# Small Pool memset into a new scratch column ahead of each softmax-sum DMA issued from the Pool queue

A Trainium2 kernel in raw Bass, reviewed for correctness before it was run.

## The reference

~~~python
import numpy as np
import jax
import jax.numpy as jnp
def _softmax(x, axis=-1):
    return jax.nn.softmax(x, axis=axis)
def _gelu(x):
    return jax.nn.gelu(x, approximate=True)
def _silu(x):
    return jax.nn.silu(x)
def _sigmoid(x):
    return jax.nn.sigmoid(x)
def _layernorm(x, axis=-1, eps=1e-05):
    m = jnp.mean(x, axis=axis, keepdims=True)
    v = jnp.var(x, axis=axis, keepdims=True)
    return (x - m) / jnp.sqrt(v + eps)
def _scatter_add(tgt, idx, src, axis=0):
    return tgt.at[idx].add(src)
def _segment_sum(src, seg, n):
    return jax.ops.segment_sum(src, seg, n)
kernel_name = 'mk_xattn_ffn_d2_seqx_r4_c0152f'
def setup_inputs(seed: int=0):
    np.random.seed(seed)
    _w = jnp.asarray
    def _rec_inputs():
        import jax
        import jax.numpy as jnp
        _rk = jax.random.key(seed)
        x = 7.22e-05 + 1 * jax.random.normal(jax.random.fold_in(_rk, 1), (32, 128, 1024), jnp.float32)
        _lenS = 128 - jax.random.randint(jax.random.fold_in(_rk, 7), (32,), 0, max(1, 128 // 4) + 1, jnp.int32)
        _lenS2 = 128 - jax.random.randint(jax.random.fold_in(_rk, 8), (32,), 0, max(1, 128 // 4) + 1, jnp.int32)
        _ctx_4096P = jax.random.normal(jax.random.fold_in(_rk, 11), (32, 16, 1024), jnp.float32)
        _ctx_4096c = jax.random.dirichlet(jax.random.fold_in(_rk, 511), 0.3 * jnp.ones((16,), jnp.float32), (32, 128))
        _ctx_4096t = jnp.einsum('bsk,bkd->bsd', _ctx_4096c, _ctx_4096P)
        _ctx_4096t = _ctx_4096t * jax.lax.rsqrt(jnp.mean(jnp.square(_ctx_4096t)) + 1e-12) * 0.953939
        ctx_4096 = 4.13588e-05 + 0.999923 * (_ctx_4096t + 0.3 * jax.random.normal(jax.random.fold_in(_rk, 611), (32, 128, 1024), jnp.float32))
        return (x, ctx_4096)
    x, ctx_4096 = _rec_inputs()
    def _L0_xattn_setup():
        import jax, jax.numpy as jnp
        import numpy as np
        B, C, T = (4, 128, 1024)
        DQK = 64
        key = jax.random.key(seed)
        ks = jax.random.split(key, 8)
        s = 1.0 / np.sqrt(C)
        return {'x': jax.random.normal(ks[0], (B, C, T), dtype=jnp.float32), 'init': jax.random.normal(ks[1], (B, C, T), dtype=jnp.float32), 'Wq': jax.random.normal(ks[2], (DQK, C), dtype=jnp.float32) * s, 'bq': jax.random.normal(ks[3], (DQK,), dtype=jnp.float32) * s, 'Wk': jax.random.normal(ks[4], (DQK, C), dtype=jnp.float32) * s, 'bk': jax.random.normal(ks[5], (DQK,), dtype=jnp.float32) * s, 'Wv': jax.random.normal(ks[6], (C, C), dtype=jnp.float32) * s, 'bv': jax.random.normal(ks[7], (C,), dtype=jnp.float32) * s}
    _L0_xattn_all = _L0_xattn_setup()
    _L0_xattn_in = {k: v for k, v in _L0_xattn_all.items() if k in ('Wq', 'bq', 'Wk', 'bk', 'Wv', 'bv')}
    del _L0_xattn_all
    def _L0_ffn_setup():
        import jax, jax.numpy as jnp
        import numpy as np
        @jax.custom_vjp
        def ste_sign(w):
            return jnp.sign(w)
        def _ste_fwd(w):
            return (jnp.sign(w), w)
        def _ste_bwd(w, g):
            mask = ((w > -1) & (w < 1)).astype(g.dtype)
            return (g * mask,)
        ste_sign.defvjp(_ste_fwd, _ste_bwd)
        key = jax.random.key(seed)
        k = jax.random.split(key, 6)
        B, S, H, O, E = (4, 512, 1024, 1024, 8)
        return {'x': jax.random.normal(k[0], (B, S, H), dtype=jnp.float32), 'weight': jax.random.normal(k[1], (O, H), dtype=jnp.float32) * 0.02, 'bias': jax.random.normal(k[2], (O,), dtype=jnp.float32) * 0.02, 'gate_w': jax.random.normal(k[3], (E, H), dtype=jnp.float32) * 0.02, 'in_channel_scale': jax.random.normal(k[4], (E, H), dtype=jnp.float32), 'out_channel_scale': jax.random.normal(k[5], (E, O), dtype=jnp.float32)}
    _L0_ffn_all = _L0_ffn_setup()
    _L0_ffn_in = {k: v for k, v in _L0_ffn_all.items() if k in ('weight', 'bias', 'gate_w', 'in_channel_scale', 'out_channel_scale')}
    del _L0_ffn_all
    def _L1_xattn_setup():
        import jax, jax.numpy as jnp
        import numpy as np
        TEXT_DIM = 1024
        FEATURE_DIM = 1024
        def _xavier_uniform(key, shape):
            fan_in, fan_out = (shape[1], shape[0])
            limit = float(np.sqrt(6.0 / (fan_in + fan_out)))
            return jax.random.uniform(key, shape, jnp.float32, -limit, limit)
        key = jax.random.key(seed)
        k1, k2, k3, k4 = jax.random.split(key, 4)
        text = jax.random.normal(k1, (8, 512, TEXT_DIM), jnp.float32)
        features = jax.random.normal(k2, (8, 144, FEATURE_DIM), jnp.float32)
        Wq = _xavier_uniform(k3, (FEATURE_DIM, TEXT_DIM))
        bq = jnp.zeros((FEATURE_DIM,), jnp.float32)
        Wk = _xavier_uniform(k4, (FEATURE_DIM, FEATURE_DIM))
        bk = jnp.zeros((FEATURE_DIM,), jnp.float32)
        return {'text': text, 'features': features, 'Wq': Wq, 'bq': bq, 'Wk': Wk, 'bk': bk}
    _L1_xattn_all = _L1_xattn_setup()
    _L1_xattn_in = {k: v for k, v in _L1_xattn_all.items() if k in ('Wq', 'bq', 'Wk', 'bk')}
    del _L1_xattn_all
    def _L1_ffn_setup():
        import jax, jax.numpy as jnp
        import numpy as np
        ALPHA = 32
        R = 16
        SCALING = ALPHA / R
        key = jax.random.key(seed)
        k1, k2, k3, k4 = jax.random.split(key, 4)
        B_, S, D = (4, 512, 1024)
        H, r, O = (8, R, 1024)
        x = jax.random.normal(k1, (B_, S, D), dtype=jnp.float32)
        A = jax.random.normal(k2, (H, r, D), dtype=jnp.float32) * 0.02
        Bm = jax.random.normal(k3, (H, O, r), dtype=jnp.float32) * 0.02
        Wr = jax.random.normal(k4, (H, D), dtype=jnp.float32) * 0.02
        br = jnp.zeros((H,), dtype=jnp.float32)
        return {'x': x, 'A': A, 'B': Bm, 'Wr': Wr, 'br': br}
    _L1_ffn_all = _L1_ffn_setup()
    _L1_ffn_in = {k: v for k, v in _L1_ffn_all.items() if k in ('A', 'B', 'Wr', 'br')}
    del _L1_ffn_all
    return {'x': x, 'ctx_4096': ctx_4096, 'L0_xattn_Wq': _L0_xattn_in['Wq'], 'L0_xattn_bq': _L0_xattn_in['bq'], 'L0_xattn_Wk': _L0_xattn_in['Wk'], 'L0_xattn_bk': _L0_xattn_in['bk'], 'L0_xattn_Wv': _L0_xattn_in['Wv'], 'L0_xattn_bv': _L0_xattn_in['bv'], 'L0_ffn_weight': _L0_ffn_in['weight'], 'L0_ffn_bias': _L0_ffn_in['bias'], 'L0_ffn_gate_w': _L0_ffn_in['gate_w'], 'L0_ffn_in_channel_scale': _L0_ffn_in['in_channel_scale'], 'L0_ffn_out_channel_scale': _L0_ffn_in['out_channel_scale'], 'L1_xattn_Wq': _L1_xattn_in['Wq'], 'L1_xattn_bq': _L1_xattn_in['bq'], 'L1_xattn_Wk': _L1_xattn_in['Wk'], 'L1_xattn_bk': _L1_xattn_in['bk'], 'L1_ffn_A': _L1_ffn_in['A'], 'L1_ffn_B': _L1_ffn_in['B'], 'L1_ffn_Wr': _L1_ffn_in['Wr'], 'L1_ffn_br': _L1_ffn_in['br']}
def reference(x, ctx_4096, L0_xattn_Wq, L0_xattn_bq, L0_xattn_Wk, L0_xattn_bk, L0_xattn_Wv, L0_xattn_bv, L0_ffn_weight, L0_ffn_bias, L0_ffn_gate_w, L0_ffn_in_channel_scale, L0_ffn_out_channel_scale, L1_xattn_Wq, L1_xattn_bq, L1_xattn_Wk, L1_xattn_bk, L1_ffn_A, L1_ffn_B, L1_ffn_Wr, L1_ffn_br):
    import jax
    import jax.numpy as jnp
    def _L0_xattn_ref(x, init, Wq, bq, Wk, bk, Wv, bv):
        import jax, jax.numpy as jnp
        import numpy as np
        B, C, T = (4, 128, 1024)
        DQK = 64
        q = jnp.einsum('dc,bct->btd', Wq, init) + bq
        k = jnp.einsum('dc,bct->bdt', Wk, init) + bk[None, :, None]
        R = jnp.einsum('btd,bds->bts', q, k)
        attention = jax.nn.softmax(R, axis=-1)
        v = jnp.einsum('oc,bct->bto', Wv, x) + bv
        out = jnp.einsum('bts,bsc->bct', attention, v)
        return out
    def _L0_ffn_ref(x, weight, bias, gate_w, in_channel_scale, out_channel_scale):
        import jax, jax.numpy as jnp
        import numpy as np
        @jax.custom_vjp
        def ste_sign(w):
            return jnp.sign(w)
        def _ste_fwd(w):
            return (jnp.sign(w), w)
        def _ste_bwd(w, g):
            mask = ((w > -1) & (w < 1)).astype(g.dtype)
            return (g * mask,)
        ste_sign.defvjp(_ste_fwd, _ste_bwd)
        B, S, H = x.shape
        xf = x.reshape(-1, H)
        router_logits = xf @ gate_w.T
        routing = jax.nn.softmax(router_logits.astype(jnp.float32), axis=1).astype(x.dtype)
        in_scale = routing @ in_channel_scale
        out_scale = routing @ out_channel_scale
        wb = ste_sign(weight)
        out = xf * in_scale @ wb.T * out_scale + bias
        return out.reshape(B, S, -1)
    def _L1_xattn_ref(text, features, Wq, bq, Wk, bk):
        import jax, jax.numpy as jnp
        import numpy as np
        TEXT_DIM = 1024
        FEATURE_DIM = 1024
        def _xavier_uniform(key, shape):
            fan_in, fan_out = (shape[1], shape[0])
            limit = float(np.sqrt(6.0 / (fan_in + fan_out)))
            return jax.random.uniform(key, shape, jnp.float32, -limit, limit)
        Q = jnp.einsum('btx,dx->btd', text, Wq) + bq
        K = jnp.einsum('bpx,dx->bpd', features, Wk) + bk
        scale = 1.0 / jnp.sqrt(jnp.asarray(K.shape[-1], K.dtype))
        scores = jnp.einsum('btd,bpd->btp', Q, K) * scale
        attn = jax.nn.softmax(scores, axis=-1)
        attended = jnp.einsum('btp,bpd->btd', attn, features)
        return attended
    def _L1_ffn_ref(x, A, B, Wr, br):
        import jax, jax.numpy as jnp
        import numpy as np
        ALPHA = 32
        R = 16
        SCALING = ALPHA / R
        H = A.shape[0]
        router_logits = jnp.einsum('bsd,hd->bsh', x, Wr) + br
        scores = H * jax.nn.softmax(router_logits, axis=-1)
        low = jnp.einsum('bsd,hrd->bshr', x, A)
        out = jnp.einsum('bshr,hor,bsh->bso', low, B, scores)
        return SCALING * out
    x = x + _L0_xattn_ref(_layernorm(x, axis=-1), ctx_4096, L0_xattn_Wq, L0_xattn_bq, L0_xattn_Wk, L0_xattn_bk, L0_xattn_Wv, L0_xattn_bv)
    x = x + _L0_ffn_ref(_layernorm(x, axis=-1), L0_ffn_weight, L0_ffn_bias, L0_ffn_gate_w, L0_ffn_in_channel_scale, L0_ffn_out_channel_scale)
    x = x + _L1_xattn_ref(_layernorm(x, axis=-1), ctx_4096, L1_xattn_Wq, L1_xattn_bq, L1_xattn_Wk, L1_xattn_bk)
    x = x + _L1_ffn_ref(_layernorm(x, axis=-1), L1_ffn_A, L1_ffn_B, L1_ffn_Wr, L1_ffn_br)
    return x
_drawn_inputs = setup_inputs
def setup_inputs(seed=0):
    import zlib
    import numpy as np
    out = dict(_drawn_inputs(seed))
    spreads = {'L1_xattn_bq': (0.0, 2.0), 'L1_xattn_bk': (0.0, 2.0), 'L1_ffn_br': (0.0, 2.0)}
    factors = {'L0_xattn_bk': 64.0, 'L0_xattn_bv': 3.514, 'L0_ffn_bias': 8.0}
    for name, (base, spread) in spreads.items():
        noise = np.random.default_rng([zlib.crc32(name.encode()), seed]).standard_normal(out[name].shape)
        drawn = base * np.exp(spread * noise) if base else spread * noise
        out[name] = jnp.asarray(drawn.astype(out[name].dtype))
    for name, factor in factors.items():
        out[name] = (out[name] * factor).astype(out[name].dtype)
    return out
~~~

## The kernel before

This version passed the check below.

Parts that the change does not touch are left out, as marked.

~~~python
from contextlib import ExitStack
import concourse.bass as bass
from concourse import mybir
F32 = mybir.dt.float32
F32R = mybir.dt.float32r
ALU = mybir.AluOpType
ACT = mybir.ActivationFunctionType
AX_X = mybir.AxisListType.X
P = 128
HALF = 512
EPS = 1e-5
class Steps:
    def __init__(self, sem, per):
        self.sem, self.per = sem, per
    def begin(self, b):
        self.base, self.n = b * self.per, 0
    def chain(self, engine, instruction):
        self.n += 1
        instruction.then_inc(self.sem, 1)
        engine.wait_ge(self.sem, self.base + self.n)
    def end(self):
        assert self.n == self.per, (self.n, self.per)
def build(nc, x, ctx_, wq0, bq0, wk0, bk0, wv0, bv0, w_ffn, b_ffn, gate, ics, ocs,
          wq1, bq1, wk1, bk1, a1, b1, wr1, br1, out):
    NB, S, D = x.shape
    DQK = wq0.shape[0]
    E = gate.shape[0]
    R = a1.shape[1]
    HR = E * R
    T = D // P
    SCALE1 = float(D) ** -0.5
    LORA = 2.0 * E
    TS = T // 2
    assert S == P and HR == P and 2 * DQK == P and D == 2 * HALF
    top = ExitStack()
    with top:
        def sb(name, shape, dt=F32, stack=top):
            return stack.enter_context(nc.sbuf_tensor(name, shape, dt))
        def sem(name, stack=top):
            return stack.enter_context(nc.semaphore(name))
# ... lines 41 to 69 left out
        with ExitStack() as tmp:
# ... lines 71 to 94 left out
            bank = [tmp.enter_context(nc.psum_tensor(f"setup{i}", [P, HALF], F32)) for i in range(8)]
# ... lines 96 to 124 left out
            with nc.Block() as block:
                @block.sync
                def _(sp):
# ... lines 128 to 133 left out
                    for n, ft in enumerate(f_order):
                        sp.dma_start(of_tile(ft, wk_nat_split, wk_nat_whole),
                                     wk1[:, ft * P:(ft + 1) * P].rearrange("(t p) f -> p t f", p=P)).then_inc(wk_in[n], 16)
                @block.gpsimd
                def _(pool):
                    nc.gpsimd.memset(ident[:, :], 0.0).then_inc(ident_made, 1)
                    pool.wait_ge(ident_made, 1)
                    nc.gpsimd.affine_select(out=ident[:, :], in_=ident[:, :], compare_op=ALU.not_equal, fill=1.0,
                                            base=0, pattern=[[-1, P]], channel_multiplier=1).then_inc(ident_made, 1)
                    nc.gpsimd.memset(ones[:, :], 1.0).then_inc(ones_made, 1)
                    nc.gpsimd.memset(minus_half[:, :], -0.5)
                @block.scalar
                def _(act):
# ... lines 147 to 219 left out
                        if kind == "small":
                            nc.vector.tensor_copy(wqkT[:, :], s[:, 0:P])
                            last = nc.vector.tensor_copy(wvT[:, :], s[:, P:2 * P])
                        elif kind == "gate":
                            nc.vector.tensor_copy(gateT[:, :, :], s[:, 0:T * 2 * E].rearrange("p (t e) -> p t e", t=T))
                            last = nc.vector.tensor_copy(
                                lowT[:, :, HR:HR + E], s[:, 0:T * 2 * E].rearrange("p (t e) -> p t e", t=T)[:, :, E:2 * E])
                        elif kind == "low":
                            last = nc.vector.tensor_copy(lowT[:, 4 * i:4 * i + 4, 0:HR],
                                                         s[:, :].rearrange("p (t e) -> p t e", t=4))
                        elif kind == "b":
                            cols = slice(i * HALF, (i + 1) * HALF)
                            nc.vector.tensor_copy(bT_hi[:, cols], s[:, :]).then_inc(b_hi_made, 1)
                            dve.wait_ge(b_hi_made, i + 1)
                            last = nc.vector.tensor_tensor(bT_lo[:, cols], s[:, :], bT_hi[:, cols].bitcast(F32), ALU.subtract)
                        elif kind == "bk_rows":
                            last = nc.vector.tensor_copy(bk_rows[:, i * HALF:(i + 1) * HALF], s[0:2, :])
                        elif kind == "bk_col":
                            nc.vector.tensor_copy(key_bias[:, :], s[:, 0:T])
                            last = nc.vector.tensor_copy(bqbk[:, :], s[:, T:T + 1])
                        elif kind == "m":
                            ft, cols = f_order[i // 2], slice((i % 2) * HALF, (i % 2 + 1) * HALF)
                            if ft < TS:
                                nc.vector.tensor_copy(m_hi[:, ft, cols], s[:, :]).then_inc(m_hi_made, 1)
                                dve.wait_ge(m_hi_made, 2 * ft + i % 2 + 1)
                                last = nc.vector.tensor_tensor(m_lo[:, ft, cols], s[:, :], m_hi[:, ft, cols].bitcast(F32), ALU.subtract)
                            else:
                                last = nc.vector.tensor_copy(m_whole[:, ft - TS, cols], s[:, :])
                        elif kind == "bq_rows":
                            last = nc.vector.tensor_copy(bq_rows[:, f_order[i] * P:(f_order[i] + 1) * P], s[0:2, 0:P])
                        else:
                            last = nc.vector.tensor_copy(query_bias[:, i * HALF:(i + 1) * HALF], s[:, :])
                        last.then_inc(copied, 1)
                        if kind == "b" and i == 1:
                            split_keys(0)
                            split_keys(1)
                        if kind == "bq_rows" and i + 2 < T:
                            split_keys(i + 2)
                @block.tensor
                def _(pe):
                    mm = nc.tensor.matmul
                    pe.wait_ge(ident_made, 2)
                    for n, (kind, i) in enumerate(groups):
                        if n >= 8:
                            by_act = groups[n - 8][0] == "sign"
                            pe.wait_ge(signed if by_act else copied,
                                       sum((g[0] == "sign") == by_act for g in groups[:n - 7]))
                        s = bank[n % 8]
                        if kind == "small":
                            pe.wait_ge(small_in, 9 * 16)
                            for j in range(2):
                                last = nc.tensor.transpose(s[:, j * P:(j + 1) * P], small[:, j, :], ident[:, :])
                        elif kind == "gate":
                            for t in range(T):
                                last = nc.tensor.transpose(s[:, t * 2 * E:(t + 1) * 2 * E], g_nat[:, t * P:(t + 1) * P],
                                                           ident[0:2 * E, 0:2 * E])
                        elif kind in ("low", "b"):
                            if kind == "low" and i == 0:
                                pe.wait_ge(low_in, 16 * (1 + E))
                            for j in range(4):
                                src = a_nat if kind == "low" else b_nat
                                last = nc.tensor.transpose(s[:, j * P:(j + 1) * P], src[:, 4 * i + j, :], ident[:, :])
                        elif kind == "sign":
                            if i % T == 0:
                                pe.wait_ge(wf_in[i // T], 16)
                            for j in range(4):
                                last = nc.tensor.transpose(s[:, j * P:(j + 1) * P],
                                                           (wf_first, wf_last)[i // T][:, j, (i % T) * P:(i % T + 1) * P], ident[:, :])
                        elif kind == "bk_rows":
                            if i == 0:
                                pe.wait_ge(bias_split, 6)
                                pe.wait_ge(wq_hi_made, T)
                                pe.wait_ge(wq_lo_made, T)
                            for t in range(T):
                                mm(s[0:2, :], bk_parts[:, t, :], wq_hi[:, t, i * HALF:(i + 1) * HALF], start=t == 0, stop=False)
                                last = mm(s[0:2, :], bk_first[:, t, :], wq_lo[:, t, i * HALF:(i + 1) * HALF], start=False, stop=t == T - 1)
                        elif kind == "bk_col":
                            pe.wait_ge(ones_made, 1)
                            pe.wait_ge(copied, sum(g[0] != "sign" for g in groups[:n]))
                            for j in range(T):
                                mm(s[:, j:j + 1], bk_rows[:, j * P:(j + 1) * P], ones[0:2, 0:1], start=True, stop=True)
                            for t in range(T):
                                last = mm(s[:, T:T + 1], bq1_col[:, t:t + 1].to_broadcast([P, P]), bk1_col[:, t:t + 1],
                                          start=t == 0, stop=t == T - 1)
                        elif kind == "m":
                            k, cols = i // 2, slice((i % 2) * HALF, (i % 2 + 1) * HALF)
                            lo = of_tile(f_order[k], wk_lo_split, wk_lo_whole)
                            if i % 2 == 0:
                                pe.wait_ge(wq_hi_made, T)
                                pe.wait_ge(wq_lo_made, T)
                                pe.wait_ge(wk_hi_made, k + 1)
                                pe.wait_ge(wk_lo_made, k + 1)
                            for t in range(T):
                                mm(s[:, :], wk_hi[k % 2][:, t, :], wq_hi[:, t, cols], start=t == 0, stop=False)
                                mm(s[:, :], wk_hi[k % 2][:, t, :], wq_lo[:, t, cols], start=False, stop=False)
                                last = mm(s[:, :], lo[:, t, :], wq_hi[:, t, cols], start=False, stop=t == T - 1)
                        elif kind == "bq_rows":
                            lo = of_tile(f_order[i], wk_lo_split, wk_lo_whole)
                            pe.wait_ge(bias_split, 6)
                            for t in range(T):
                                mm(s[0:2, 0:P], bq_parts[:, t, :], wk_hi[i % 2][:, t, :], start=t == 0, stop=False)
                                last = mm(s[0:2, 0:P], bq_first[:, t, :], lo[:, t, :], start=False, stop=t == T - 1)
                        else:
                            pe.wait_ge(copied, sum(g[0] != "sign" for g in groups[:n - i]))
                            last = mm(s[:, :], ones[0:2, 0:1].to_broadcast([2, P]), bq_rows[:, i * HALF:(i + 1) * HALF],
                                      start=True, stop=True)
                        last.then_inc(filled, 1)
        with ExitStack() as shared_memory:
            c_in = sb("c_in", [P, D], F32, shared_memory)
            xn = sb("xn", [P, D], F32, shared_memory)
        y_hi = sb("y_hi", [P, T, P], F32R)
        y_lo = sb("y_lo", [P, T, P], F32R)
        v_hi = sb("v_hi", [P, T, P], F32R)
        v_lo = sb("v_lo", [P, T, P], F32R)
        q_hl = sb("q_hl", [P, D], F32R)
        q_m = sb("q_m", [P, D], F32R)
        k_hh = sb("k_hh", [P, D], F32R)
        k_l1 = sb("k_l1", [P, D], F32R)
        cT_hi = sb("cT_hi", [P, TS, P], F32R)
        cT_lo = sb("cT_lo", [P, TS, P], F32R)
        cT_whole = sb("cT_whole", [P, T - TS, P])
        neg_max = sb("neg_max", [P, T])
        prob = [sb(f"prob{i}", [P, D]) for i in range(2)]
        p_hi = [sb(f"p_hi{i}", [P, D], F32R) for i in range(2)]
        p_lo = [sb(f"p_lo{i}", [P, D], F32R) for i in range(2)]
        p_sum = sb("p_sum", [P, D])
        x1 = sb("x1", [P, D])
        kw = x1
        kwT = sb("kwT", [P, T, P])
        den_inv = sb("den_inv", [P, T])
        den_rows = prob[0]
        unread = prob[1]
        res = sb("res", [P, D])
        xnT = sb("xnT", [P, T, P])
        oscale = sb("oscale", [P, D])
        c_val = sb("c_val", [P, D])
        stat = [sb(f"stat{i}", [P, 12]) for i in range(4)]
        mean_var = [sb(f"mean_var{i}", [P, 2]) for i in range(4)]
        neg_mean = [sb(f"neg_mean{i}", [P, 1]) for i in range(4)]
        var_eps = [sb(f"var_eps{i}", [P, 1]) for i in range(4)]
        rstd = [sb(f"rstd{i}", [P, 1]) for i in range(4)]
        shift = [sb(f"shift{i}", [P, 1]) for i in range(4)]
        logit = sb("logit", [P, E])
        r_max = [sb(f"r_max{i}", [P, 1]) for i in range(3)]
        r_bias = sb("r_bias", [P, 1])
        r_exp = [sb(f"r_exp{i}", [P, E]) for i in range(2)]
        r_sum = [sb(f"r_sum{i}", [P, 1]) for i in range(3)]
        r_inv = [sb(f"r_inv{i}", [P, 1]) for i in range(3)]
        route = sb("route", [P, E])
        route1 = sb("route1", [P, E])
        route3 = sb("route3", [P, 96], F32R)
        route3T = sb("route3T", [96, P], F32R)
        key_sum = sb("key_sum", [P, 1])
        key_col = sb("key_col", [P, 1])
        xn_1 = xn_3 = p_sum
        xn_2 = oscale
        result = oscale
        attn = sb("attn", [P, P])
        attnT = sb("attnT", [P, P])
        low = sb("low", [P, HR])
        lowT_hi = sb("lowT_hi", [P, P], F32R)
        lowT_lo = sb("lowT_lo", [P, P], F32R)
        def psum(name, shape):
            return top.enter_context(nc.psum_tensor(name, shape, F32))
        scores = [psum(f"scores{i}", [P, D]) for i in range(2)]
        acc = psum("acc", [P, D])
        shared = [psum(f"shared{i}", [P, HALF]) for i in range(2)]
        const_made = sem("const_made")
        c_loaded = sem("c_loaded")
        xn_loaded = sem("xn_loaded")
        x1_loaded = sem("x1_loaded")
        val_loaded = sem("val_loaded")
        stored = sem("stored")
        var_ready = [sem(f"var_ready{i}") for i in range(4)]
        shift_ready = [sem(f"shift_ready{i}") for i in range(4)]
        normed = [sem(f"normed{i}") for i in range(4)]
        cT_done = sem("cT_done")
        qk_done = sem("qk_done")
        doubled = sem("doubled")
        v_done = sem("v_done")
        maxscores_done = sem("maxscores_done")
        kw_done = sem("kw_done")
        max_turned = sem("max_turned")
        scores_done = sem("scores_done")
        pv_done = sem("pv_done")
        den_done = sem("den_done")
        den_turned = sem("den_turned")
        kwT_done = sem("kwT_done")
        xnT_done = [None] + [sem(f"xnT_done{i}") for i in (1, 2, 3)]
        route_done = sem("route_done")
        routeT_done = sem("routeT_done")
        iscale_done = sem("iscale_done")
        oscale_done = sem("oscale_done")
        ffn_done = sem("ffn_done")
        sc1_done = sem("sc1_done")
        attnT_done = sem("attnT_done")
        att_done = sem("att_done")
        low_done = sem("low_done")
        lowT_done = sem("lowT_done")
        out_done = sem("out_done")
        cT_hi_ready = sem("cT_hi_ready")
        cT_lo_ready = sem("cT_lo_ready")
        cT_whole_ready = sem("cT_whole_ready")
        k_hi_ready = sem("k_hi_ready")
        q_hi_ready = sem("q_hi_ready")
        q_ready = sem("q_ready")
        k_ready = sem("k_ready")
        v_hi_ready = sem("v_hi_ready")
        v_ready = sem("v_ready")
        row_max = sem("row_max")
        kw_ready = sem("kw_ready")
        max_ready = sem("max_ready")
        exp_ready = sem("exp_ready")
        p_hi_ready = sem("p_hi_ready")
        p_lo_ready = sem("p_lo_ready")
        p_summed = sem("p_summed")
        den_inv_ready = sem("den_inv_ready")
        den_rows_ready = sem("den_rows_ready")
        x1_ready = sem("x1_ready")
        kwT_ready = sem("kwT_ready")
        key_col_ready = sem("key_col_ready")
        xnT_a_ready = [None] + [sem(f"xnT_a_ready{i}") for i in (1, 2, 3)]
        xnT_b_ready = [None] + [sem(f"xnT_b_ready{i}") for i in (1, 2, 3)]
        biased = sem("biased")
        r_max_ready = sem("r_max_ready")
        r_exp_ready = sem("r_exp_ready")
        route_ready = sem("route_ready")
        routeT_ready = sem("routeT_ready")
        y_ready = sem("y_ready")
        y_hi_ready = sem("y_hi_ready")
        y_lo_ready = sem("y_lo_ready")
        oscale_ready = sem("oscale_ready")
        x2_ready = sem("x2_ready")
        s_max_ready = sem("s_max_ready")
        attn_ready = sem("attn_ready")
        attnT_ready = sem("attnT_ready")
        x3_ready = sem("x3_ready")
        l_max_ready = sem("l_max_ready")
        l_exp_ready = sem("l_exp_ready")
        low_ready = sem("low_ready")
        lowT_hi_ready = sem("lowT_hi_ready")
        lowT_lo_ready = sem("lowT_lo_ready")
        out_ready = sem("out_ready")
        dve_prepare = Steps(sem("dve_prepare"), 2)
        dve_attend = Steps(sem("dve_attend"), 4)
        dve_chain = Steps(sem("dve_chain"), 14)
        pool_norm = [Steps(sem(f"pool_norm{i}"), 1) for i in range(4)]
        act_chain = Steps(sem("act_chain"), 1)
        KW_UNITS = (4, 5, 7, 8, 11, 12, 13, 14, 16)
        def half(h):
            return slice(h * HALF, (h + 1) * HALF)
        def tile4(buf, h):
            return buf[:, 4 * h:4 * h + 4, :].rearrange("p t c -> p (t c)")
        def nth(per, b, n):
            if isinstance(b, int):
                return max(0, per * min(b, NB - 1) + n)
            return b * per + n
        def iterations(engine, body):
            for k in range(3):
                body(k, True, k >= 1, k >= 2)
            with engine.Fori(3, NB) as k:
                body(k, True, True, True)
            body(NB, False, True, True)
            body(NB + 1, False, False, True)
        with nc.Block() as block:
            @block.sync
            def _(sp):
                def body(k, prepare, attend, chain):
                    b, a, c = k, k - 1, k - 2
                    if chain:
                        sp.wait_ge(att_done, nth(2, c - 1, 2))
                        sp.dma_start(c_val[:, :], ctx_[c]).then_inc(val_loaded, 16)
                    if prepare:
                        sp.wait_ge(ffn_done, nth(2, c, 2))
                        sp.wait_ge(cT_done, nth(2, b - 1, 2))
                        sp.dma_start(c_in[:, :], ctx_[b]).then_inc(c_loaded, 16)
                        sp.wait_ge(v_done, nth(2, b - 1, 2))
                        sp.dma_start(xn[:, :], x[b]).then_inc(xn_loaded, 16)
                    if attend:
                        sp.wait_ge(kwT_done, nth(2, a, 2))
                        sp.dma_start(x1[:, :], x[a]).then_inc(x1_loaded, 16)
                    if prepare:
                        sp.wait_ge(q_hi_ready, nth(2, b, 2))
                        sp.dma_start(q_m[DQK:P, :].bitcast(F32), q_hl[0:DQK, :].bitcast(F32)).then_inc(doubled, 16)
                        sp.wait_ge(k_hi_ready, nth(2, b, 2))
                        sp.dma_start(k_hh[0:DQK, :].bitcast(F32), k_hh[DQK:P, :].bitcast(F32)).then_inc(doubled, 16)
                    if chain:
                        sp.wait_ge(out_ready, nth(2, c, 2))
                        sp.dma_start(out[c], result[:, :]).then_inc(stored, 16)
                iterations(sp, body)
                sp.wait_ge(stored, 16 * NB)
            @block.gpsimd
            def _(pool):
                def norm_scale(i, b):
                    pool.wait_ge(var_ready[i], nth(1, b, 1))
                    pool.wait_ge(normed[i], nth(1, b - 1, 1))
                    pool_norm[i].begin(b)
                    pool_norm[i].chain(pool, nc.gpsimd.tensor_tensor(rstd[i][:, :], var_eps[i][:, :], minus_half[:, :], ALU.pow))
                    nc.gpsimd.tensor_tensor(shift[i][:, :], neg_mean[i][:, :], rstd[i][:, :], ALU.mult).then_inc(shift_ready[i], 1)
                    pool_norm[i].end()
                def body(k, prepare, attend, chain):
                    b, a, c = k, k - 1, k - 2
                    if chain:
                        pool.wait_ge(x1_ready, nth(2, c, 2))
                        pool.wait_ge(out_ready, nth(2, c - 1, 2))
                        nc.gpsimd.tensor_tensor(res[:, :], x1[:, :], bias_rows[:, :], ALU.add).then_inc(biased, 1)
                    for s in range(T):
                        if attend:
                            pool.wait_ge(exp_ready, nth(8, a, s + 1))
                            if s == 0:
                                pool.wait_ge(xnT_done[1], nth(2, c, 2))
                                pool.wait_ge(den_done, nth(1, a - 1, 1))
                                pool.dma_start(p_sum[:, :], prob[0][:, :]).then_inc(p_summed, 16)
                            else:
                                pool.wait_ge(p_summed, nth(128, a, 16 * s))
                                pool.dma_start(p_sum[:, :], prob[s % 2][:, :], accum_op=ALU.add).then_inc(p_summed, 16)
                        if chain and s == 2:
                            norm_scale(2, c)
                        if prepare and s == 4:
                            norm_scale(0, b)
                    if chain:
                        norm_scale(3, c)
                    if attend:
                        norm_scale(1, a)
                iterations(pool, body)
            @block.scalar
            def _(act):
                def normalize(i, b, to, src):
                    act.wait_ge(shift_ready[i], nth(1, b, 1))
                    nc.scalar.activation(to[:, :], src[:, :], ACT.Identity, bias=shift[i][:, :],
                                         scale=rstd[i][:, :]).then_inc(normed[i], 1)
                def transposed_half(i, c):
                    act.wait_ge(xnT_done[i], nth(2, c, 1))
                    nc.scalar.activation(tile4(xnT, 0), shared[0][:, :], ACT.Identity).then_inc(xnT_a_ready[i], 1)
                def body(k, prepare, attend, chain):
                    b, a, c = k, k - 1, k - 2
                    if chain:
                        act.wait_ge(xnT_done[3], nth(2, c - 1, 2))
                        normalize(1, c, xn_1, x1)
                        act.wait_ge(low_done, nth(1, c - 1, 1))
                        transposed_half(1, c)
                    if chain:
                        act.wait_ge(r_max_ready, nth(1, c, 1))
                        nc.scalar.activation(r_exp[0][:, :], shared[0][:, 0:E], ACT.Exp, bias=r_max[0][:, :],
                                             accum_out=r_sum[0][:, :]).then_inc(r_exp_ready, 1)
                        act.wait_ge(routeT_done, nth(1, c, 1))
                        act.wait_ge(oscale_done, nth(2, c - 1, 2))
                        nc.scalar.activation(route3T[:, :], shared[1][0:96, 0:P], ACT.Identity).then_inc(routeT_ready, 1)
                    if attend:
                        act.wait_ge(kw_done, nth(2, a, 1))
                        act.wait_ge(biased, nth(1, a - 1, 1))
                        nc.scalar.activation(kw[:, half(0)], acc[:, half(0)], ACT.Identity).then_inc(kw_ready, 1)
                    if chain:
                        for h in range(2):
                            act.wait_ge(y_ready, nth(2, c, h + 1))
                            act.wait_ge(ffn_done, nth(2, c - 1, 2))
                            nc.scalar.activation(tile4(y_hi, h), tile4(xnT, h), ACT.Identity).then_inc(y_hi_ready, 1)
                    if chain:
                        for h in range(2):
                            act.wait_ge(oscale_done, nth(2, c, h + 1))
                            act.wait_ge(stored, nth(16, c - 1, 16))
                            nc.scalar.activation(oscale[:, half(h)], shared[h][:, :], ACT.Identity).then_inc(oscale_ready, 1)
                    if attend:
                        act.wait_ge(kw_done, nth(2, a, 2))
                        nc.scalar.activation(kw[:, half(1)], acc[:, half(1)], ACT.Identity).then_inc(kw_ready, 1)
                    for s in range(T):
                        if chain and s == 1:
                            act.wait_ge(key_col_ready, nth(1, c, 1))
                        if attend:
                            act.wait_ge(scores_done, nth(8, a, s + 1))
                            act.wait_ge(p_lo_ready, nth(8, a, s - 1))
                            act.wait_ge(p_summed, nth(128, a, 16 * (s - 1)))
                            nc.scalar.activation(prob[s % 2][:, :], scores[s % 2][:, :], ACT.Exp).then_inc(exp_ready, 1)
                        if chain and s == 4:
                            act.wait_ge(y_lo_ready, nth(2, c, 2))
                            transposed_half(2, c)
                        if attend:
                            act.wait_ge(exp_ready, nth(8, a, s + 1))
                            act.wait_ge(pv_done, nth(8, a, s - 1))
                            nc.scalar.activation(p_hi[s % 2][:, :], prob[s % 2][:, :], ACT.Identity).then_inc(p_hi_ready, 1)
                        if chain and s == 3:
                            act.wait_ge(x2_ready, nth(2, c, 2))
                            normalize(2, c, xn_2, res)
                        if chain and s == 6:
                            act_chain.begin(c)
                            act.wait_ge(s_max_ready, nth(1, c, 1))
                            act_chain.chain(act, nc.scalar.activation(r_bias[:, :], r_max[1][:, :], ACT.Identity, scale=SCALE1))
                            act_chain.end()
                            act.wait_ge(attnT_done, nth(1, c - 1, 1))
                            nc.scalar.activation(attn[:, :], shared[0][:, 0:P], ACT.Exp, bias=r_bias[:, :], scale=SCALE1,
                                                 accum_out=r_sum[1][:, :]).then_inc(attn_ready, 1)
                        if prepare and s == 6:
                            normalize(0, b, xn, xn)
                        if chain and s == 6:
                            act.wait_ge(attnT_done, nth(1, c, 1))
                            act.wait_ge(att_done, nth(2, c - 1, 2))
                            nc.scalar.activation(attnT[:, :], shared[1][:, 0:P], ACT.Identity).then_inc(attnT_ready, 1)
                    if prepare:
                        for h in range(2):
                            act.wait_ge(qk_done, nth(2, b, h + 1))
                            nc.scalar.activation(q_hl[0:DQK, half(h)], scores[0][0:DQK, half(h)], ACT.Identity,
                                                 bias=bqk_col[0:DQK, :]).then_inc(q_hi_ready, 1)
                            nc.scalar.activation(k_hh[DQK:P, half(h)], scores[0][DQK:P, half(h)], ACT.Identity,
                                                 bias=bqk_col[DQK:P, :]).then_inc(k_hi_ready, 1)
                    if attend:
                        for h in range(2):
                            act.wait_ge(den_turned, nth(2, a, h + 1))
                            act.wait_ge(x1_ready, nth(2, a - 1, 2))
                            nc.scalar.activation(den_rows[:, half(h)], scores[1][:, half(h)], ACT.Identity).then_inc(den_rows_ready, 1)
                    if prepare:
                        act.wait_ge(cT_done, nth(2, b, 1))
                        act.wait_ge(kw_done, nth(2, b - 1, 2))
                        nc.scalar.activation(cT_hi[:, :, :].rearrange("p t c -> p (t c)"), shared[0][:, :],
                                             ACT.Identity).then_inc(cT_hi_ready, 1)
                    if chain:
                        act.wait_ge(den_done, nth(1, a, 1))
                        normalize(3, c, xn_3, res)
                    if prepare:
                        act.wait_ge(cT_done, nth(2, b, 2))
                        nc.scalar.activation(cT_whole[:, :, :].rearrange("p t c -> p (t c)"), shared[1][:, :],
                                             ACT.Identity).then_inc(cT_whole_ready, 1)
                    if chain:
                        act.wait_ge(sc1_done, nth(1, c, 1))
                        transposed_half(3, c)
                    if prepare:
                        act.wait_ge(v_done, nth(2, b, 1))
                        act.wait_ge(pv_done, nth(8, b - 1, 8))
                        nc.scalar.activation(tile4(v_hi, 0), scores[1][:, half(0)], ACT.Identity).then_inc(v_hi_ready, 1)
                        act.wait_ge(v_done, nth(2, b, 2))
                        nc.scalar.activation(tile4(v_hi, 1), scores[1][:, half(1)], ACT.Identity).then_inc(v_hi_ready, 1)
                    if chain:
                        act.wait_ge(l_max_ready, nth(1, c, 1))
                        nc.scalar.activation(r_exp[1][:, :], logit[:, :], ACT.Exp, bias=r_max[2][:, :],
                                             accum_out=r_sum[2][:, :]).then_inc(l_exp_ready, 1)
                        act.wait_ge(lowT_done, nth(1, c, 1))
                        act.wait_ge(out_done, nth(2, c - 1, 2))
                        nc.scalar.activation(lowT_hi[:, :], shared[1][:, 0:P], ACT.Identity).then_inc(lowT_hi_ready, 1)
                iterations(act, body)
            @block.vector
            def _(dve):
                nc.vector.memset(k_l1[0:DQK, :].bitcast(F32), 0.0).then_inc(const_made, 1)
                nc.vector.memset(q_m[0:DQK, :].bitcast(F32), 0.0).then_inc(const_made, 1)
                nc.vector.memset(route3[:, :].bitcast(F32), 0.0).then_inc(const_made, 1)
                dve.wait_ge(const_made, 3)
                nc.vector.memset(k_l1[0:T, :].bitcast(F32), 1.0).then_inc(const_made, 1)
                dve.wait_ge(const_made, 4)
                def statistics(steps, i, b, src):
                    dve.wait_ge(shift_ready[i], nth(1, b - 1, 1))
                    nc.vector.bn_stats(stat[i][:, 0:6], src[:, half(0)])
                    steps.chain(dve, nc.vector.bn_stats(stat[i][:, 6:12], src[:, half(1)]))
                    nc.vector.memset(var_eps[i][:, :], EPS)
                    steps.chain(dve, nc.vector.bn_aggr(mean_var[i][:, :], stat[i][:, :]))
                    nc.vector.tensor_scalar(neg_mean[i][:, :], mean_var[i][:, 0:1], -1.0, None, ALU.mult)
                    nc.vector.tensor_tensor(var_eps[i][:, :], mean_var[i][:, 1:2], var_eps[i][:, :], ALU.add).then_inc(var_ready[i], 1)
                def row_maximum(a, t):
                    dve.wait_ge(maxscores_done, nth(8, a, t + 1))
                    dve.wait_ge(max_turned, nth(1, a - 1, 1))
                    nc.vector.tensor_reduce(neg_max[:, t:t + 1], scores[t % 2][:, :], AX_X, ALU.max,
                                            negate=True).then_inc(row_max, 1)
                def transposed_half(i, c):
                    dve.wait_ge(xnT_done[i], nth(2, c, 2))
# ... lines 681 to 1072 left out
_INS = ['x', 'ctx_4096', 'L0_xattn_Wq', 'L0_xattn_bq', 'L0_xattn_Wk', 'L0_xattn_bk', 'L0_xattn_Wv', 'L0_xattn_bv',
        'L0_ffn_weight', 'L0_ffn_bias', 'L0_ffn_gate_w', 'L0_ffn_in_channel_scale', 'L0_ffn_out_channel_scale',
        'L1_xattn_Wq', 'L1_xattn_bq', 'L1_xattn_Wk', 'L1_xattn_bk', 'L1_ffn_A', 'L1_ffn_B', 'L1_ffn_Wr', 'L1_ffn_br']
def kernel(**inputs):
# ... lines 1077 to 1082 left out
    for name in _INS:
        a = np.ascontiguousarray(inputs[name])
        arrays[f"in_{name}"] = a
        args.append(nc.dram_tensor(f"in_{name}", a.shape, mybir.dt.from_np(a.dtype), kind="ExternalInput").ap())
    args.append(nc.dram_tensor("out_x", inputs["x"].shape, mybir.dt.float32, kind="ExternalOutput").ap())
# ... lines 1088 to 1090 left out
~~~

## The change

The eight probability tiles of an attention step are summed into `p_sum` by a copy DMA followed by seven accumulating DMAs, all issued from the Pool queue. The change adds a one-column scratch tile, `turn`, and has Pool clear it after the waits and immediately before each of those DMAs. The memset makes Pool take a turn as an ordinary engine instruction before it generates descriptors. No result reads `turn`, so the arithmetic is meant to stay the same.

~~~diff
--- before.py
+++ after.py
@@ -361,8 +361,9 @@
         shift = [sb(f"shift{i}", [P, 1]) for i in range(4)]
         logit = sb("logit", [P, E])
         r_max = [sb(f"r_max{i}", [P, 1]) for i in range(3)]
         r_bias = sb("r_bias", [P, 1])
+        turn = sb("turn", [P, 1])
         r_exp = [sb(f"r_exp{i}", [P, E]) for i in range(2)]
         r_sum = [sb(f"r_sum{i}", [P, 1]) for i in range(3)]
         r_inv = [sb(f"r_inv{i}", [P, 1]) for i in range(3)]
         route = sb("route", [P, E])
@@ -528,11 +529,13 @@
                             pool.wait_ge(exp_ready, nth(8, a, s + 1))
                             if s == 0:
                                 pool.wait_ge(xnT_done[1], nth(2, c, 2))
                                 pool.wait_ge(den_done, nth(1, a - 1, 1))
+                                nc.gpsimd.memset(turn[:, :], 0.0)
                                 pool.dma_start(p_sum[:, :], prob[0][:, :]).then_inc(p_summed, 16)
                             else:
                                 pool.wait_ge(p_summed, nth(128, a, 16 * s))
+                                nc.gpsimd.memset(turn[:, :], 0.0)
                                 pool.dma_start(p_sum[:, :], prob[s % 2][:, :], accum_op=ALU.add).then_inc(p_summed, 16)
                         if chain and s == 2:
                             norm_scale(2, c)
                         if prepare and s == 4:
~~~

## The check

The check is the build for the chip, then a run in the instruction-level simulator with its race detector on. The run must end, and the outputs must be finite and agree with the reference within bounds. The ways it can end:

A. it passes
B. a data race: two accesses to the same memory (SBUF, PSUM or DRAM) that nothing orders, a PSUM bank conflict among them
C. a semaphore race: a wait that different increments can meet, or an increment or clear that is not ordered with a wait and can change what the wait sees
D. deadlock or hang: instructions wait on each other for ever, whether the build finds the cycle, the simulator stops, or the run times out
E. NaN or inf turns up in an output or on the way
F. wrong values: finite, but they differ from the reference by more than the check allows
G. a read of memory that was never written or still holds another tile's data, or an access out of bounds
H. the build refuses the kernel: no space, an operand or instruction that the hardware rules do not allow, or a check of the builder such as low-precision accumulation
I. the chip stops the program with an error

## The review, before the run

The change touches one new tensor, `turn` ([P, 1], fp32), and two sites in the Pool body. Values, waits and increments elsewhere are unchanged.

**Semaphore counts.** The memsets carry no `then_inc`. `p_summed` still gains 16 per DMA and 128 per attend trip, which matches `nth(128, a, 16 * s)`. No count moves, and no new wait exists that could block.

**The DMA's own operands.** `wait_ge(exp_ready, nth(8, a, s + 1))` still precedes the read of `prob[s % 2]`. `wait_ge(p_summed, ...)` still precedes the next accumulate into `p_sum`. For s = 0, `xnT_done[1]` and `den_done` still guard the overwrite of `p_sum`. A memset between wait and DMA does not weaken these, since the waits stand in the same Pool stream ahead of both.

**Legality and space.** A Pool memset of fp32 SBUF has precedents in `ident`, `ones` and `minus_half`. The tile adds 4 bytes per partition before any padding. SBUF is well used here, as the aliases `kw = x1`, `den_rows = prob[0]` and the `c_in`/`xn` overlay show. Overflow from one column is possible but unlikely.

**Uninitialised reads and numerics.** Nothing reads `turn`. The softmax sums see the same bytes in the same order.

**Who writes `turn`, and what orders the writes.** Pool writes it 8 times per attend trip and 256 times over 32 batches, always the same bytes. No other engine touches it, so the only possible conflict is write after write on Pool.

Take a = 0, in trip k = 1, where `chain` is false:
- s = 0: `memset(turn)`, then a DMA that raises `p_summed` to 16.
- s = 1: wait `exp_ready >= 2`, wait `p_summed >= 16`, then `memset(turn)`.

The second memset waits for the DMA, not for the first memset. The first memset has no increment, and the DMA does not touch `turn`. That DMA signals from the DMA engines. Its completion proves the memset finished only if issue from the Pool queue is taken to follow completion of earlier Pool compute. The Trainium skill's "GPSIMD Engine Reference" says that completion of a Pool instruction gates whatever waits on its semaphore and does not hold back the next Pool instruction.

`norm_scale` does order some pairs. Its `pool_norm[i].chain` waits on a Pool instruction that is later than the memset, and in-order completion then covers the memset. It runs after s = 2 (chain trips), after s = 4 (prepare trips) and after the s loop. The pairs s = 0→1, 1→2, 3→4, 5→6 and 6→7 never get such a wait.

On silicon each Q7 core writes its own 16 partitions in order, and both writes store 0.0, so the value cannot be wrong. The doubt is whether the race detector accepts program order on one engine for two writes.

The surrounding code suggests that it may not. The Vector preamble puts `dve.wait_ge(const_made, 3)` between `memset(k_l1[0:DQK, :])` and the overlapping `memset(k_l1[0:T, :])`, a pure same-engine write after write. ACT waits on its own `exp_ready` before reading `prob`. Repeated writes of `rstd`, `shift`, `res`, `prob` and `p_hi` are each covered by a wait that leads back to the earlier write. `turn` is the only visible buffer rewritten with no wait on its previous writer.

**Least trusted place:** the unsignalled `nc.gpsimd.memset(turn[:, :], 0.0)` at s = 1, against the one at s = 0. A pass requires that the detector exempts same-engine write after write, or that it counts a Pool-issued DMA as following earlier Pool compute.

Chances: A 42%, B 50%, C 1%, D 2%, E 0.5%, F 1%, G 0.5%, H 2.5%, I 0.5%.

Forecast: B

## The result

The version failed with a data race.

~~~text
RaceCondition: Single-core race (core 0)
WRITE(turn) without proper synchronization with prior op WRITE(turn) which is Pool instruction #13, but this WRITE is only synchronized with Pool instructions through #12.
Prior Instruction I-1198 :  PL Memset wait:S[den_done]>=0 out=[dt.float32@turn_set:[[1, 128], [1, 1]]] mode=Const constant=0 
Current Instruction I-1202 :  PL Memset wait:S[p_summed]>=16 out=[dt.float32@turn_set:[[1, 128], [1, 1]]] mode=Const constant=0 
~~~

## The repair

A later version passed the same check. Against the failing version:

~~~diff
--- before.py
+++ after.py
@@ -428,18 +428,19 @@
         v_hi_ready = sem("v_hi_ready")
         v_ready = sem("v_ready")
         row_max = sem("row_max")
         kw_ready = sem("kw_ready")
         max_ready = sem("max_ready")
         exp_ready = sem("exp_ready")
         p_hi_ready = sem("p_hi_ready")
         p_lo_ready = sem("p_lo_ready")
         p_summed = sem("p_summed")
+        turned = sem("turned")
         den_inv_ready = sem("den_inv_ready")
         den_rows_ready = sem("den_rows_ready")
         x1_ready = sem("x1_ready")
         kwT_ready = sem("kwT_ready")
         key_col_ready = sem("key_col_ready")
         xnT_a_ready = [None] + [sem(f"xnT_a_ready{i}") for i in (1, 2, 3)]
         xnT_b_ready = [None] + [sem(f"xnT_b_ready{i}") for i in (1, 2, 3)]
         biased = sem("biased")
         r_max_ready = sem("r_max_ready")
@@ -520,27 +521,28 @@
                     pool_norm[i].end()
                 def body(k, prepare, attend, chain):
                     b, a, c = k, k - 1, k - 2
                     if chain:
                         pool.wait_ge(x1_ready, nth(2, c, 2))
                         pool.wait_ge(out_ready, nth(2, c - 1, 2))
                         nc.gpsimd.tensor_tensor(res[:, :], x1[:, :], bias_rows[:, :], ALU.add).then_inc(biased, 1)
                     for s in range(T):
                         if attend:
+                            pool.wait_ge(turned, nth(8, a, s))
                             pool.wait_ge(exp_ready, nth(8, a, s + 1))
                             if s == 0:
                                 pool.wait_ge(xnT_done[1], nth(2, c, 2))
                                 pool.wait_ge(den_done, nth(1, a - 1, 1))
-                                nc.gpsimd.memset(turn[:, :], 0.0)
+                                nc.gpsimd.tensor_tensor(turn[:, :], minus_half[:, :], minus_half[:, :], ALU.mult).then_inc(turned, 1)
                                 pool.dma_start(p_sum[:, :], prob[0][:, :]).then_inc(p_summed, 16)
                             else:
                                 pool.wait_ge(p_summed, nth(128, a, 16 * s))
-                                nc.gpsimd.memset(turn[:, :], 0.0)
+                                nc.gpsimd.tensor_tensor(turn[:, :], minus_half[:, :], minus_half[:, :], ALU.mult).then_inc(turned, 1)
                                 pool.dma_start(p_sum[:, :], prob[s % 2][:, :], accum_op=ALU.add).then_inc(p_summed, 16)
                         if chain and s == 2:
                             norm_scale(2, c)
                         if prepare and s == 4:
                             norm_scale(0, b)
                     if chain:
                         norm_scale(3, c)
                     if attend:
                         norm_scale(1, a)
~~~

## Which parts matter

Each of these was run through the same check:

- only the part of the repair at lines 437 to 437 (from `den_inv_ready = sem("den_inv_ready")`) of the failing version: failed with a data race, as before
- the repair without its part at lines 529 to 529 (from `pool.wait_ge(exp_ready, nth(8, a, s + 1))`) of the failing version: failed with a data race, as before
- the repair without its part at lines 533 to 533 (from `nc.gpsimd.memset(turn[:, :], 0.0)`) of the failing version: deadlocked ("DeadlockException: Deadlock detected! / simulate(): machine quiescent with 14 timeline(s) still parked — deadlock: /   core 0 I-1101: parked on SemWait { wait: SyncWait { sync_type: semaphore, id: 162, ant_name: Some("kwT_done"), wait_mode: sem_ge_imm, wait_value: Some(2), wait_reg: None }, receive_overhead_ns: 0 }")
- the repair without its part at lines 537 to 537 (from `nc.gpsimd.memset(turn[:, :], 0.0)`) of the failing version: deadlocked ("DeadlockException: Deadlock detected! / simulate(): machine quiescent with 22 timeline(s) still parked — deadlock: /   core 0 I-1101: parked on SemWait { wait: SyncWait { sync_type: semaphore, id: 162, ant_name: Some("kwT_done"), wait_mode: sem_ge_imm, wait_value: Some(2), wait_reg: None }, receive_overhead_ns: 0 }")

## Why

**Fault.** Both sites put `nc.gpsimd.memset(turn[:, :], 0.0)` in front of a Pool DMA. The memset has no `then_inc`, and `turn` is one buffer written eight times per attend trip. No semaphore can therefore show directly that one write has finished before the next begins.

**Matching the message to the code.** The current instruction waits on `p_summed` >= 16. `nth(128, a, 16 * s)` gives 16 only for a = 0, s = 1. The prior instruction waits on `den_done` >= 0, which is `nth(1, a - 1, 1)` at a = 0: max(0, -1 + 1) = 0. These are the s = 0 and s = 1 memsets of trip k = 1.

**Order of events in that trip.**
- s = 0: Pool issues the memset, then the copy DMA that adds 16 to `p_summed`.
- s = 1: Pool waits for `exp_ready` >= 2 and `p_summed` >= 16, then issues the second memset.

The `p_summed` wait proves that the DMA finished. The DMA neither reads nor writes `turn`, and its increment is not the memset's. The message says so: with that wait in force, the write is ordered only "through #12", and the first memset is #13.

What #12 is has not been printed. The last Pool compute instruction before the s = 0 memset is the `shift` multiply of `norm_scale(0, 0)` in trip k = 0. It increments `shift_ready[0]`, so a path through `exp_ready` back to it is plausible, but this is an inference.

**What the repair does.** It has three working pieces besides the declaration of `turned`:
- each write of `turn` now carries `.then_inc(turned, 1)`, at both sites;
- `pool.wait_ge(turned, nth(8, a, s))` precedes each write.

Before step s of trip a, exactly 8a + s increments have been issued, which is the value waited for. Every write thus waits for the completion of all earlier ones, over all trips. This removes the unordered pair and is not a mere silencing of the check.

**What the part runs decide.**
- The semaphore declaration alone: the race stays.
- Everything except the wait: the race stays, so an increment that nobody waits for orders nothing.
- Without the s = 0 site: at k = 1, s = 0 the memset adds nothing. At s = 1 Pool waits for `turned` >= 1, and every remaining increment lies after that wait in Pool's own order. Pool is stuck.
- Without the s ≥ 1 site: `turned` reaches 1 at s = 0, and the wait at s = 1 passes. The write at s = 1 adds nothing, and Pool stops at s = 2, waiting for 2.

The deadlock reports name a waiter on `kwT_done` >= 2. A printed line with that value is SP's `sp.wait_ge(kwT_done, nth(2, a, 2))` at a = 0. It would be a consequence of Pool standing still. The links between the two run through lines left out.

**Not settled.** The repair also replaces the memset by `tensor_tensor(turn, minus_half, minus_half, ALU.mult)`. That swap was never run apart from the increments. A smaller repair by this reasoning keeps the memset, declares `turned`, adds `.then_inc(turned, 1)` at both sites and adds the wait (not run). The run reports only the first pair, so whether later pairs would also have been reported was not seen.

## On a chip

Probably only the checker objects. The Trainium skill's "GPSIMD Engine Reference" gives each Q7 core its own 16 partitions and lets it start the next instruction after finishing its share of the last, so two writes of one partition come from one core in turn. In the code, both writes store 0.0 and no printed line reads `turn`; no chip run is shown.

## The review in hindsight

The forecast was right, and the pair it worked through (a = 0, trip k = 1, s = 0 against s = 1) is the pair the tool named. The deciding step was "The second memset waits for the DMA, not for the first memset", backed by the Vector preamble, where `dve.wait_ge(const_made, 3)` separates two overlapping writes by one engine.

The review left two matters open: whether the detector exempts write after write on one engine, and whether a Pool-issued DMA counts as following earlier Pool compute. The message answers both with no, because it raises the race while the wait on `p_summed` >= 16 is in force. No real flaw affects the outcome.

## What to carry to other kernels

Under this check, a scratch buffer that nobody reads still needed its repeated writes ordered: program order on one engine did not order two Pool writes, and a wait on a DMA issued after the first write did not either. When an instruction is added inside a loop, look for its own increment, or one on a later compute instruction of the same engine, and for a wait on it, or for an explicit drain, before the next write. Adding only the increments, or the wait with increments at only some of the sites it counts, failed too: the part runs ended in the same race or in a deadlock.
